# A change to a kernel

A Trainium2 kernel in Tile for eight cores. Each change is traced through the code before it is run; then its result is given, and at the end why.

## The inputs

From the reference program:

~~~python
kernel_name = 'mk_adaln_d1_jaxref_r4_0b277d'
~~~

The reference program's inputs, by name, type and shape, before any split over the cores:

~~~text
L0_attn_x: bfloat16 [2, 2048, 256]
L0_attn_W_q: bfloat16 [256, 256]
L0_attn_b_q: bfloat16 [256]
L0_attn_W_k: bfloat16 [256, 256]
L0_attn_b_k: bfloat16 [256]
L0_attn_W_v: bfloat16 [256, 256]
L0_attn_b_v: bfloat16 [256]
L0_attn_W_o: bfloat16 [256, 256]
L0_attn_b_o: bfloat16 [256]
L0_attn_W_s: bfloat16 [256, 256]
L0_ffn_router_w: bfloat16 [256, 8]
L0_ffn_router_b: bfloat16 [8]
L0_ffn_w1: bfloat16 [8, 256, 1024]
L0_ffn_b1: bfloat16 [8, 1024]
L0_ffn_w2: bfloat16 [8, 1024, 256]
L0_ffn_b2: bfloat16 [8, 256]
L0_c: bfloat16 [2, 256]
L0_wmod: bfloat16 [256, 1536]
~~~

## The kernel

This version passes the check below. Parts that the changes do not touch are left out, as marked.

~~~python
import concourse.bass as bass
import concourse.tile as tile
from concourse import mybir
from concourse.masks import make_identity
from concourse.libnrt import PhysicalAddress, get_dma_mask_from_physical, logical_to_physical_core_id
from concourse.kernels.custom_comms.mesh import tile_mesh_alltoall_device, tile_mesh_allgather_device
BF = mybir.dt.bfloat16
HF = mybir.dt.float16
F32 = mybir.dt.float32
I32 = mybir.dt.int32
U32 = mybir.dt.uint32
A = mybir.AluOpType
ACT = mybir.ActivationFunctionType
X = mybir.AxisListType.X
GRP = [list(range(8))]
CENTER = 4.0
OFF = 4.0
NS = 512
RN = 512 ** 0.5
WARM = 14
FORCE = 0.5
ROUNDS = 5
NP = 4
n4 = 4 // NP
def input_shard_spec():
    hd = ("core_b", "hbm")
    return {
        "L0_attn_W_s": (None, hd),
        "L0_attn_W_k": (None, hd),
        "L0_attn_W_v": (None, hd),
        "L0_attn_b_k": (hd,),
    }
def kernel(tc, ins, outs):
    nc = tc.nc
    out = outs[0]
    ins = {k: v[tuple(slice(None) for _ in v.shape)] for k, v in ins.items()}
    x = ins["L0_attn_x"]
    pid = nc.partition_id()
    bat = pid // 4
    st = tc.sbuf_pool(name="static", bufs=1)
    with st as st, nc.allow_non_contiguous_dma("small strided loads"), nc.allow_low_precision("bf16 compute"):
        body(tc, nc, ins, out, x, pid, bat, st)
def body(tc, nc, ins, out, x, pid, bat, st):
    V, S, G, T, SP = nc.vector, nc.scalar, nc.gpsimd, nc.tensor, nc.sync
    def tl(shape, dt, name):
        return st.tile(shape, dt, name=name)
# ... lines 47 to 54 left out
    S.dma_start(out=cTb[:, :, 0], in_=ins["L0_c"][bass.ds(bat, 1), :].rearrange("b (kt k) -> k (b kt)", k=128))
    cT = tl([128, 2, 2], BF, "cT")
    wmod = tl([128, 2, 1536], BF, "wmod")
# ... lines 58 to 62 left out
    S.dma_start(out=ws[:], in_=ins["L0_attn_W_s"].rearrange("(kt k) n -> k kt n", k=128))
    wk = tl([128, 2, 64], BF, "wk")
    G.dma_start(out=wk[:], in_=ins["L0_attn_W_k"].rearrange("(kt k) n -> k kt n", k=128))
# ... lines 66 to 74 left out
    ET = mybir.EngineType
# ... lines 76 to 79 left out
    identb = tl([128, 128], BF, "identb")
    G.tensor_copy(out=identb[:], in_=identf[:])
    identh = tl([128, 128], HF, "identh")
    G.tensor_copy(out=identh[:], in_=identf[:])
# ... lines 84 to 117 left out
    QT = tl([128, 4, 512], HF, "QT")
    KT = tl([128, 4, 512], HF, "KT")
# ... lines 120 to 123 left out
    recv = tl([128, 4, 8, 64], HF, "recv")
    modr = tl([128, 1024], F32, "modr")
    x1 = tl([128, 4, 256], F32, "x1")
    def silu(dst, src, shape, nm):
        e = tl(shape, F32, nm + "_e")
        S.activation(out=e[:], in_=src, func=ACT.Exp, scale=-1.0)
        V.tensor_scalar(out=e[:], in0=e[:], scalar1=1.0, scalar2=None, op0=A.add)
        V.reciprocal(out=e[:], in_=e[:])
        V.tensor_tensor(out=dst, in0=src, in1=e[:], op=A.mult)
    ap = tc.alloc_tile_pool(name="ap", bufs=1, space=bass.MemoryType.PSUM)
    asb = tc.alloc_tile_pool(name="asb", bufs=2)
    def ps2(name):
        return ap.tile([128, 2, 512], F32, name=name, tag="s", bufs=3)
    mp = [ap, 1]
    def misc(shape, dt, name):
        return mp[0].tile(shape, dt, name=name, tag="misc", bufs=mp[1])
    def accb(shape, dt, name):
        return ap.tile(shape, dt, name=name, tag="acc", bufs=1)
    pw = misc([128, 512], F32, "pw")
    def keep_warm(n):
        for _ in range(n):
            T.matmul(pw[:], lhsT=warm[:, 0:128], rhs=warm[:], start=True, stop=True)
    scb = tl([128, 2, 1], HF, "scb")
    sc2 = tl([128, 2, 2], HF, "sc2")
# ... lines 148 to 152 left out
    def bn(i):
        st6 = asb.tile([128, 4, 6], F32, name="st6")
        for jj in range(4):
            V.bn_stats(out=st6[:, jj, :], in_=x_sb[:, jj, i, :])
            yield
        for jj in range(4):
            V.bn_aggr(out=mv[:, i, jj, :], in_=st6[:, jj, :])
        yield
    def run(*gens):
        for g in gens:
            for _ in g:
                pass
    def nrsqrt(y, v, shape, nm, iters):
        t = asb.tile(shape, F32, name=nm + "t", tag=nm + "t")
        V.tensor_scalar(out=t[:].bitcast(I32), in0=v.bitcast(I32), scalar1=1, scalar2=None, op0=A.logical_shift_right)
        V.tensor_scalar(out=y.bitcast(I32), in0=t[:].bitcast(I32), scalar1=-1.0, scalar2=1597463007.0, op0=A.mult, op1=A.add)
        for _ in range(iters):
            V.scalar_tensor_tensor(out=t[:], in0=v, scalar=0.5, in1=y, op0=A.mult, op1=A.mult)
            V.tensor_tensor(out=t[:], in0=t[:], in1=y, op=A.mult)
            V.scalar_tensor_tensor(out=y, in0=t[:], scalar=-1.5, in1=y, op0=A.add, op1=A.mult)
    def rst(i, n):
        if i < 2:
            S.activation(out=rstd[:, i:i + n, :], in_=mv[:, i:i + n, :, 1], func=ACT.Sqrt, bias=epsb[:])
            yield
            V.reciprocal(out=rstd[:, i:i + n, :], in_=rstd[:, i:i + n, :])
        else:
            ve = asb.tile([128, n, 4], F32, name="ve4")
            V.tensor_scalar(out=ve[:], in0=mv[:, i:i + n, :, 1], scalar1=1e-5, scalar2=None, op0=A.add)
            nrsqrt(rstd[:, i:i + n, :], ve[:], [128, n, 4], "ln1", 2)
        V.scalar_tensor_tensor(out=nmr[:, i:i + n, :], in0=mv[:, i:i + n, :, 0], scalar=-1.0, in1=rstd[:, i:i + n, :], op0=A.mult, op1=A.mult)
        yield
    def xnorm(i, jj, eng):
        if eng is S:
            S.activation(out=xn[:, i, jj, :], in_=x_sb[:, jj, i, :], func=ACT.Identity, scale=rstd[:, i, jj:jj + 1], bias=nmr[:, i, jj:jj + 1])
        else:
            eng.tensor_scalar(out=xn[:, i, jj, :], in0=x_sb[:, jj, i, :], scalar1=mv[:, i, jj, 0:1], scalar2=rstd[:, i, jj:jj + 1], op0=A.subtract, op1=A.mult)
    def prep(i):
        run(bn(i), rst(i, 1))
        for jj in range(4):
            xnorm(i, jj, V)
    def qproj(i, pq):
        for kt in range(2):
            T.matmul(pq, lhsT=wqx[:, kt, :], rhs=hT[:, kt, i, :], start=kt == 0, stop=kt == 1)
            if kt == 0:
                yield
        qo = QT0[:, i, :].rearrange("p (s q j) -> p j s q", s=8, j=4)
        V.tensor_scalar(out=qo, in0=pq.rearrange("p (j s q) -> p j s q", s=8, j=4), scalar1=bqc[:], scalar2=None, op0=A.add)
    def kproj(i, pk):
        for kt in range(2):
            T.matmul(pk, lhsT=wkv[:, kt, 0:128], rhs=hT[:, kt, i, :], start=kt == 0, stop=kt == 1)
        S.activation(out=KT[:, i, :], in_=pk, func=ACT.Identity, bias=bkc[:])
    def vmm(i):
        pv = ps2("pv")
        pvv = pv[:].rearrange("p a (b c) -> p (a b) c", b=2)
        for jj in range(4):
            for kt in range(2):
                T.matmul(pvv[:, jj, 0:192], lhsT=hT[:, kt, i, jj * 128:(jj + 1) * 128], rhs=wkv[:, kt, :], start=kt == 0, stop=kt == 1)
        return pvv
    def vxevac(i, pvv):
        S.copy(out=Vx[:, 4 * i:4 * i + 4, :, 0:16], in_=pvv[:, :, 128:192].rearrange("p t (h d) -> p t h d", h=4))
    def qshift(i, getp):
        pz = getp([128, 512], F32, "pz")
        T.matmul(pz[:], lhsT=Mb[:], rhs=QT0[:, i, :], start=True, stop=True)
        P = asb.tile([128, 512], HF, name="P")
        V.scalar_tensor_tensor(out=P[:], in0=pz[:], scalar=1.0 / 64, in1=QT0[:, i, :], op0=A.mult, op1=A.mult)
        yield
        pe2 = getp([128, 4, 16], F32, "pe2")
        for qt in range(4):
            T.matmul(pe2[:, qt, 0:4], lhsT=P[:, qt * 128:(qt + 1) * 128], rhs=onesS[:], start=True, stop=True)
            T.matmul(pe2[:, qt, 4:12], lhsT=QT0[:, i, qt * 128:(qt + 1) * 128], rhs=kb8[:], start=True, stop=True)
        m16 = asb.tile([128, 4, 8], F32, name="m16")
        V.tensor_copy(out=m16[:], in_=pe2[:, :, 4:12])
        va = asb.tile([128, 4, 4], F32, name="va")
        V.tensor_tensor(out=va[:], in0=m16[:, :, 0:4], in1=m16[:, :, 0:4], op=A.mult)
        V.scalar_tensor_tensor(out=va[:], in0=pe2[:, :, 0:4], scalar=64.0, in1=va[:], op0=A.mult, op1=A.subtract)
        V.tensor_scalar(out=va[:], in0=va[:], scalar1=1e-12, scalar2=1e30, op0=A.max, op1=A.min)
        y = asb.tile([128, 4, 4], F32, name="y_")
        if i == 0:
            S.activation(out=y[:], in_=va[:], func=ACT.Sqrt)
        else:
            nrsqrt(y[:], va[:], [128, 4, 4], "sd", 1)
        V.scalar_tensor_tensor(out=m16[:, :, 0:4], in0=m16[:, :, 0:4], scalar=-OFF, in1=m16[:, :, 4:8], op0=A.add, op1=A.add)
        if i == 0:
            V.scalar_tensor_tensor(out=sh[:, :, :, 16], in0=y[:], scalar=-CENTER, in1=m16[:, :, 0:4], op0=A.mult, op1=A.subtract)
        else:
            V.scalar_tensor_tensor(out=y[:], in0=y[:], scalar=CENTER, in1=va[:], op0=A.mult, op1=A.mult)
            V.tensor_tensor(out=sh[:, :, :, 16], in0=y[:], in1=m16[:, :, 0:4], op=A.subtract)
        yield
        yield 0
        psh = getp([128, 512], F32, "psh")
        for qt in range(4):
            T.matmul(psh[:, qt * 128:(qt + 1) * 128], lhsT=sh[:, qt, :, :].rearrange("p h c -> p (h c)"), rhs=identh[:], start=True, stop=True)
        V.tensor_tensor(out=QT[:, i, :], in0=psh[:], in1=QT0[:, i, :], op=A.add)
    def kvfill(i):
        pt = misc([128, 2, 512], HF, "ptf")
        for jj in range(4):
            for kt in range(2):
                T.transpose(pt[:, kt, jj * 128:(jj + 1) * 128], xn[:, i, jj, kt * 128:(kt + 1) * 128], identh[:])
        for kt in range(2):
            V.tensor_scalar(out=hT[:, kt, i, :], in0=pt[:, kt, :], scalar1=sacol[:, 2 + kt:3 + kt], scalar2=sacol[:, kt:kt + 1], op0=A.mult, op1=A.add)
        yield
        pk = misc([128, 512], F32, "pkf")
        for kt in range(2):
            T.matmul(pk[:], lhsT=wkv[:, kt, 0:128], rhs=hT[:, kt, i, :], start=kt == 0, stop=kt == 1)
        V.tensor_scalar(out=KT[:, i, :], in0=pk[:], scalar1=bkc[:], scalar2=None, op0=A.add)
        yield
        pv = misc([128, 4, 64], F32, "pvf")
        for jj in range(4):
            for kt in range(2):
                T.matmul(pv[:, jj, :], lhsT=hT[:, kt, i, jj * 128:(jj + 1) * 128], rhs=wkv[:, kt, 128:192], start=kt == 0, stop=kt == 1)
        V.tensor_copy(out=Vx[:, 4 * i:4 * i + 4, :, 0:16], in_=pv[:].rearrange("p t (h d) -> p t h d", h=4))
        yield
    steps = [(i, kt) for i in range(4) for kt in range(16)]
    pes = {}
    accs = {}
    ahead = [0]
    def qk(t):
        while ahead[0] <= min(t, 127):
            s, hp = divmod(ahead[0], 2)
            ahead[0] += 1
            i, kt = steps[s]
            ps = ps2("ps")
            for hh in range(2):
                r = slice(64 * hp + 32 * hh, 64 * hp + 32 * hh + 32)
                T.matmul(ps[:, hh, :], lhsT=KT[r, kt // 4, (kt % 4) * 128:(kt % 4) * 128 + 128], rhs=QT[r, i, :], start=True, stop=True)
            pe = asb.tile([128, 2, 512], BF, name="pe", tag="pe", bufs=8)
            S.activation(out=pe[:], in_=ps[:], func=ACT.Exp)
            pes.setdefault(s, []).append(pe)
    wqT = tl([128, 2, 256], HF, "wqT")
    wqx = tl([128, 2, 128], HF, "wqx")
    bqc = tl([128, 1], F32, "bqc")
    bkc = tl([128, 1], F32, "bkc")
    wsf = [wsx[:, ct, :, :].rearrange("p h d -> p (h d)") for ct in range(2)]
    if True:
        keep_warm(WARM)
        run(bn(0))
        silu(scb[:], cTb[:], [128, 2, 1], "sb1")
        S.activation(out=nmr[0:1, 3, 0:1], in_=epsb[0:1, :], func=ACT.Sqrt)
        ptr = ps2("ptr")
        ptrb = ptr[:].rearrange("p a b -> p (a b)").bitcast(BF)[:, 0:512].rearrange("p (a b) -> p a b", a=2)
        for kt in range(2):
            for mt in range(2):
                T.transpose(ptrb[:, mt, kt * 128:(kt + 1) * 128], wq[:, kt, mt * 128:(mt + 1) * 128], identb[:])
        psm = accb([128, 4], F32, "psm")
        for m in range(4):
            for kt in range(2):
                T.matmul(psm[:, m:m + 1], lhsT=wmod[:, kt, m * 128:(m + 1) * 128], rhs=scb[:, kt, :], start=kt == 0, stop=kt == 1)
        G.tensor_copy(out=brow[:, :, 0:16], in_=bkr[:].rearrange("p (h d) -> p h d", h=4))
        G.tensor_copy(out=wsx[:, :, :, 0:16], in_=ws[:].rearrange("p k (h d) -> p k h d", h=4))
        G.tensor_copy(out=wkv[:, :, 0:128].rearrange("p k (h d) -> p k h d", h=4)[:, :, :, 0:16],
                      in_=wk[:].rearrange("p k (h d) -> p k h d", h=4))
        G.tensor_copy(out=wkv[:, :, 128:192], in_=wv[:])
# ... lines 305 to 310 left out
        for jj in range(4):
            xnorm(0, jj, S if jj % 2 else V)
        V.tensor_copy(out=sacol[:, 0:2], in_=psm[:, 0:2])
        V.tensor_scalar(out=sacol[:, 2:4], in0=psm[:, 2:4], scalar1=1.0, scalar2=None, op0=A.add)
        for kt in range(2):
            G.tensor_scalar(out=wkd[:, kt, :], in0=wkv[:, kt, 0:128], scalar1=sacol[:, 2 + kt:3 + kt], scalar2=RN, op0=A.mult, op1=A.mult)
        G.tensor_copy(out=sah[:], in_=sacol[:, 0:2])
        S.copy(out=wqT[:], in_=ptrb)
        keep_warm(2)
        pt0 = [ps2("pt0")[:, 0, 0:256].bitcast(HF), accb([128, 256], F32, "pt0")[:].bitcast(HF)]
        for kt in range(2):
# ... lines 322 to 326 left out
        S.activation(out=hT[:, 0, 0, :], in_=pt0[0], func=ACT.Identity, scale=sacol[:, 2:3], bias=sacol[:, 0:1])
        V.tensor_scalar(out=hT[:, 1, 0, :], in0=pt0[1], scalar1=sacol[:, 3:4], scalar2=sacol[:, 1:2], op0=A.mult, op1=A.add)
# ... lines 329 to 336 left out
        for kt in range(2):
            T.matmul(psw[0:1, 1, 128:256], lhsT=sah[:, kt:kt + 1], rhs=wkv[:, kt, 0:128], start=kt == 0, stop=kt == 1)
        S.mul(out=wqx[:], in_=psw[:, 0, 0:256].rearrange("p (a b) -> p a b", a=2), mul=0.25)
        S.mul(out=bqc[:], in_=psw[:, 1, 0:1], mul=0.25)
        V.tensor_scalar(out=pm[:], in0=pi[:], scalar1=31, scalar2=None, op0=A.bitwise_and)
        V.tensor_scalar(out=e16[:], in0=pm[:], scalar1=16.0, scalar2=None, op0=A.is_equal)
        V.tensor_tensor(out=bkc[:], in0=psw[:, 1, 1:2], in1=e16[:], op=A.add)
        V.tensor_scalar(out=kb8[:, 4:8], in0=maskB[:], scalar1=psw[:, 1, 1:2], scalar2=None, op0=A.mult)
        V.tensor_scalar(out=krow[:], in0=psw[0:1, 1, 128:256], scalar1=RN, scalar2=None, op0=A.mult)
# ... lines 346 to 350 left out
        S.copy(out=Kx[:, 0:4, :], in_=pv0[:, :, 0:128])
# ... lines 352 to 354 left out
        for kt in range(2):
            T.matmul(pm2[:, 0:128], lhsT=wkd[:, kt, :], rhs=wkd[:, kt, :], start=kt == 0, stop=False)
        T.matmul(pm2[:, 0:128], lhsT=krow[:], rhs=krow[:], start=False, stop=False)
        for t in range(nt):
            T.matmul(pm2[:, 0:128], lhsT=Kx[:, t, :], rhs=Kx[:, t, :], start=False, stop=t == nt - 1)
        T.matmul(pm2[:, 128:129], lhsT=krow[:], rhs=rone[:], start=True, stop=False)
        for t in range(nt):
            T.matmul(pm2[:, 128:129], lhsT=Kx[:, t, :], rhs=Vx[:, t, 0, 16:17], start=False, stop=t == nt - 1)
        V.tensor_tensor(out=Mb[:], in0=pm2[:, 0:128], in1=maskA[:], op=A.mult)
        V.tensor_scalar(out=kb8[:, 0:4], in0=maskB[:], scalar1=pm2[:, 128:129], scalar2=0.5 / NS, op0=A.mult, op1=A.mult)
        next(r1)
        xnorm(1, 1, G)
        xnorm(1, 3, G)
        g0 = qshift(0, lambda sh_, dt, nm: accb(sh_, dt, nm))
        next(g0)
        kproj(0, p0[:, 1, :])
        xnorm(1, 0, V)
        next(g0)
        keep_warm(5)
        xnorm(1, 2, V)
        run(g0)
        kv1 = kvfill(1)
        next(kv1)
        silu(sc2[:], cT[:], [128, 2, 2], "sb2")
        qk(2)
        next(kv1)
        prep(2)
        pg = tl([128, 1], I32, "pg")
        V.tensor_scalar(out=pg[:], in0=pi[:], scalar1=15, scalar2=None, op0=A.bitwise_and)
        gcol = tl([128, 1], F32, "gcol")
        V.tensor_scalar(out=gcol[:], in0=pg[:], scalar1=1.0, scalar2=None, op0=A.add)
        iof = tl([128, 128], F32, "iof")
        G.iota(iof[:], [[1, 128]], base=0, channel_multiplier=0, allow_small_or_imprecise_dtypes=True)
        ioh = tl([128, 128], HF, "ioh")
        G.tensor_copy(out=ioh[:], in_=iof[:])
        maskG = tl([128, 16], HF, "maskG")
        V.tensor_scalar(out=maskG[:], in0=iof[:, 1:17], scalar1=gcol[:], scalar2=None, op0=A.is_equal)
    manual.__exit__(None, None, None)
    SP.dma_start(out=wmod[:, :, 512:1536], in_=wmr[:, :, 512:1536])
    xresb = tl([128, 4, 256], BF, "xresb")
    for b in range(2):
        xo = x[b, :, :].rearrange("(s p i) d -> s p i d", s=8, i=4)
        SP.dma_start(out=xresb[64 * b:64 * b + 64, :, :], in_=xo[bass.ds(pid, 1), :, :, :].rearrange("o p i d -> (o p) i d"))
    allo = tl([128, NP, 8, n4 * 256], BF, "allo")
    wo = tl([128, 4, 256], BF, "wo")
    G.memset(wo[:], 0.0)
    for h in range(4):
        SP.dma_start(out=wo[32 * h:32 * h + 16, :, :], in_=ins["L0_attn_W_o"].rearrange("(g h d) n -> h d g n", g=4, h=4)[h, :, :, :])
    won = tl([128, 2, 256], BF, "won")
    SP.dma_start(out=won[:], in_=ins["L0_attn_W_o"].rearrange("(kt k) n -> k kt n", k=128))
    bvc = tl([128, 2], BF, "bvc")
    SP.dma_start(out=bvc[:], in_=ins["L0_attn_b_v"].rearrange("(kt k) -> k kt", k=128))
    bor = tl([1, 256], BF, "bor")
    SP.dma_start(out=bor[:], in_=ins["L0_attn_b_o"].unsqueeze(0))
    rw = tl([128, 2, 8], BF, "rw")
    SP.dma_start(out=rw[:], in_=ins["L0_ffn_router_w"].rearrange("(kt k) e -> k kt e", k=128))
    rwf = tl([128, 2, 8], F32, "rwf")
    rb = tl([1, 8], BF, "rb")
    SP.dma_start(out=rb[:], in_=ins["L0_ffn_router_b"].unsqueeze(0))
    rbf = tl([1, 8], F32, "rbf")
    G.tensor_copy(out=rwf[:], in_=rw[:])
    G.tensor_copy(out=rbf[:], in_=rb[:])
    b1r = tl([64, 128], BF, "b1r")
    SP.dma_start(out=b1r[:], in_=ins["L0_ffn_b1"].rearrange("e (m k) -> (e m) k", k=128))
    b2 = tl([128, 8, 256], BF, "b2")
    SP.dma_start(out=b2[:], in_=ins["L0_ffn_b2"].unsqueeze(0).to_broadcast([128, 8, 256]))
    w1 = tl([128, 8, 2, 1024], BF, "w1")
    w2 = tl([128, 8, 8, 256], BF, "w2")
    for e in range(8):
        SP.dma_start(out=w1[:, e, :, :], in_=ins["L0_ffn_w1"][e, :, :].rearrange("(kt k) f -> k kt f", k=128))
# ... lines 425 to 431 left out
    off = tl([128, 4, 8], F32, "off")
    oh = hT[:].rearrange("p k i (c t) -> p (k i c) t", c=4).rearrange("p (i e) t -> p i e t", i=4)
    ohT = xx[:, 0:2, :, :].rearrange("p a b d -> p (a b d)").rearrange("p (e i t) -> p e i t", e=8, i=4)
    xg = xx[:, 2, :, :].rearrange("p b d -> p (b d)").rearrange("p (k e t) -> p k e t", k=2, e=8)
    y = xx[:, 3, :, :]
    thrc8 = tl([128, 8], F32, "thrc8")
    def modstage():
        yield
        scx = tl([128, 2, 2, 64], HF, "scx")
        for b in range(2):
            for kt in range(2):
                V.tensor_copy(out=scx[:, kt, b, :], in_=sc2[:, b, kt:kt + 1].to_broadcast([128, 64]))
        for n in range(1, 3):
            pmd = misc([128, 512], F32, "pmd")
            for kt in range(2):
                T.matmul(pmd[:], lhsT=scx[:, kt, :, :].rearrange("p b t -> p (b t)"), rhs=wmod[:, kt, n * 512:(n + 1) * 512], start=kt == 0, stop=kt == 1)
                if kt == 0:
                    yield
            V.tensor_copy(out=modr[:, (n - 1) * 512:n * 512], in_=pmd[:])
            yield
        for idx in (0, 3):
            g = modr[:, idx * 256:(idx + 1) * 256]
            sgn = asb.tile([128, 256], F32, name="hn")
            G.tensor_scalar(out=sgn[:], in0=g, scalar1=0.0, scalar2=2.0, op0=A.is_ge, op1=A.mult)
            G.tensor_scalar(out=sgn[:], in0=sgn[:], scalar1=-1.0, scalar2=None, op0=A.add)
            G.tensor_tensor(out=g, in0=g, in1=sgn[:], op=A.mult)
            G.tensor_scalar(out=g, in0=g, scalar1=0.25, scalar2=None, op0=A.max)
            G.tensor_tensor(out=g, in0=g, in1=sgn[:], op=A.mult)
        G.tensor_scalar(out=modr[:, 512:768], in0=modr[:, 512:768], scalar1=1.0, scalar2=None, op0=A.add)
        pb = misc([128, 256], F32, "pb")
        for kt in range(2):
            T.matmul(pb[0:1, :], lhsT=bvc[:, kt:kt + 1], rhs=won[:, kt, :], start=kt == 0, stop=kt == 1)
        bo2 = tl([1, 256], BF, "bo2")
        V.tensor_tensor(out=bo2[:], in0=pb[0:1, :], in1=bor[:], op=A.add)
        SP.dma_start(out=wo[16:17, 0, :], in_=bo2[:])
        yield
    def routergen():
        pcol = misc([128, 2, 2, 2], F32, "pcol")
        for w, c0 in ((0, 768), (1, 1024)):
            for k2 in range(2):
                for kt in range(2):
                    T.matmul(pcol[:, w, k2, :], lhsT=wmod[:, kt, c0 + k2 * 128:c0 + k2 * 128 + 128], rhs=sc2[:, :, kt], start=kt == 0, stop=kt == 1)
        sbc = tl([128, 2, 2], F32, "sbc")
        V.tensor_copy(out=sbc[:], in_=pcol[:, 0, :, :])
        cbc = tl([128, 2, 2], F32, "cbc")
        V.tensor_scalar(out=cbc[:], in0=pcol[:, 1, :, :], scalar1=1.0, scalar2=None, op0=A.add)
        for kt in range(2):
            for b in range(2):
                V.tensor_scalar(out=rwc[:, kt, b, :], in0=rwf[:, kt, :], scalar1=cbc[:, kt, b:b + 1], scalar2=None, op0=A.mult)
        yield
        yield
        pk2 = misc([128, 2, 8], F32, "pk2")
        for b in range(2):
            r = slice(64 * b, 64 * b + 64)
            for kt in range(2):
                T.matmul(pk2[r, 0, :], lhsT=onesf[:, 0:64], rhs=rwc[:, kt, b, :], start=kt == 0, stop=kt == 1)
            yield
            for kt in range(2):
                T.matmul(pk2[r, 1, :], lhsT=sbc[:, kt, b:b + 1].to_broadcast([128, 64]), rhs=rwf[:, kt, :], start=kt == 0, stop=False)
            T.matmul(pk2[r, 1, :], lhsT=onesf[0:1, 0:64], rhs=rbf[:], start=False, stop=True)
            yield
        V.tensor_copy(out=cs[:], in_=pk2[:, 0, :])
        V.tensor_copy(out=kk[:], in_=pk2[:, 1, :])
        yield
    rwc = tl([128, 2, 2, 8], F32, "rwc")
    cs = tl([128, 8], F32, "cs")
    kk = tl([128, 8], F32, "kk")
    def b1gen():
        pb1 = misc([128, 64], BF, "pb1")
        T.transpose(pb1[:], b1r[:], identb[0:64, 0:64])
        V.tensor_copy(out=b1[:], in_=pb1[:])
        yield
    ga, sbm, cbm, gb = modr[:, 0:256], modr[:, 256:512], modr[:, 512:768], modr[:, 768:1024]
    def own(i, last=False, cand=False):
        pa = misc([128, 256], F32, "pa")
        for b in range(2):
            for hg in range(4):
                T.matmul(pa[64 * b:64 * b + 64, :], lhsT=recv[:, i, 4 * b + hg, :], rhs=wo[:, hg, :], start=hg == 0, stop=hg == 3)
        t1 = asb.tile([128, 256], F32, name="t1")
        V.tensor_tensor(out=t1[:], in0=pa[:], in1=ga, op=A.mult)
        V.tensor_tensor(out=x1[:, i, :], in0=t1[:], in1=xresb[:, i, :], op=A.add)
        st6 = asb.tile([128, 6], F32, name="st6b")
        V.bn_stats(out=st6[:], in_=x1[:, i, :])
        yield
        pht = misc([128, 2, 128], F32, "pht")
        for kt in range(2):
            T.transpose(pht[:, kt, :], x1[:, i, kt * 128:(kt + 1) * 128], identf[:])
        hnT = asb.tile([128, 2, 128], F32, name="hnT")
        if last:
            S.copy(out=hnT[:], in_=pht[:])
        else:
            V.tensor_copy(out=hnT[:], in_=pht[:])
        mv2 = asb.tile([128, 2], F32, name="mv2")
        V.bn_aggr(out=mv2[:], in_=st6[:])
        nmu = asb.tile([128, 1], F32, name="nmu")
        V.tensor_scalar(out=nmu[:], in0=mv2[:, 0:1], scalar1=-1.0, scalar2=None, op0=A.mult)
        rs2 = asb.tile([128, 1], F32, name="rs2")
        G.tensor_scalar(out=rs2[:], in0=mv2[:, 1:2], scalar1=1e-5, scalar2=None, op0=A.add)
        G.tensor_tensor(out=rs2[:], in0=rs2[:], in1=mhalf[:], op=A.pow)
        if last:
            nmr2 = asb.tile([128, 1], F32, name="nmr2")
            G.tensor_tensor(out=nmr2[:], in0=nmu[:], in1=rs2[:], op=A.mult)
        yield
        pl = misc([128, 8], F32, "pl")
        for b in range(2):
            for kt in range(2):
                T.matmul(pl[64 * b:64 * b + 64, :], lhsT=hnT[:, kt, 64 * b:64 * b + 64], rhs=rwc[:, kt, b, :], start=kt == 0, stop=kt == 1)
        lg = asb.tile([128, 8], F32, name="lg")
        V.scalar_tensor_tensor(out=lg[:], in0=cs[:], scalar=nmu[:], in1=pl[:], op0=A.mult, op1=A.add)
        V.scalar_tensor_tensor(out=lg[:], in0=lg[:], scalar=rs2[:], in1=kk[:], op0=A.mult, op1=A.add)
        mx = asb.tile([128, 1], F32, name="mx")
        V.tensor_reduce(out=mx[:], in_=lg[:], axis=X, op=A.max, negate=True)
        hn = asb.tile([128, 256], F32, name="hn")
        if last:
            S.activation(out=hn[:], in_=x1[:, i, :], func=ACT.Identity, scale=rs2[:], bias=nmr2[:])
        else:
            V.tensor_scalar(out=hn[:], in0=x1[:, i, :], scalar1=nmu[:], scalar2=rs2[:], op0=A.add, op1=A.mult)
        G.tensor_tensor(out=hn[:], in0=hn[:], in1=cbm, op=A.mult)
        G.tensor_tensor(out=h2[:, i, :], in0=hn[:], in1=sbm, op=A.add)
        yield
        if not last:
            yield 0
        ex = asb.tile([128, 8], F32, name="ex")
        se = asb.tile([128, 1], F32, name="se")
        S.activation(out=ex[:], in_=lg[:], func=ACT.Exp, bias=mx[:], accum_out=se[:])
        if cand:
            V.scalar_tensor_tensor(out=mc[:, i, :], in0=thrc8[:], scalar=se[:], in1=ex[:], op0=A.mult, op1=A.is_le)
        V.reciprocal(out=se[:], in_=se[:])
        if cand:
            V.tensor_scalar(out=off[:, i, :], in0=mc[:, i, :], scalar1=-1000.0, scalar2=1000.0, op0=A.mult, op1=A.add)
        exr = asb.tile([128, 8, 16], F32, name="exr")
        V.tensor_scalar(out=exr[:], in0=ex[:].unsqueeze(2).to_broadcast([128, 8, 16]), scalar1=se[:], scalar2=None, op0=A.mult)
# ... lines 564 to 578 left out
    def vrange():
        vm4 = asb.tile([128, 2, 4], F32, name="vm4")
        for i in range(4):
            vv = Vx[:, 4 * i:4 * i + 4, :, 0:16].rearrange("p t h d -> p (t h) d")
            V.tensor_reduce(out=vm4[:, 0, i:i + 1], in_=vv, axis=mybir.AxisListType.XY, op=A.max)
            V.tensor_reduce(out=vm4[:, 1, i:i + 1], in_=vv, axis=mybir.AxisListType.XY, op=A.min)
        vm = asb.tile([128, 2], F32, name="vm")
        V.tensor_reduce(out=vm[:, 0:1], in_=vm4[:, 0, :], axis=X, op=A.max)
        V.tensor_reduce(out=vm[:, 1:2], in_=vm4[:, 1, :], axis=X, op=A.min)
        V.tensor_scalar(out=okc[:, 8:9], in0=vm[:, 0:1], scalar1=300.0, scalar2=16.0, op0=A.is_le, op1=A.mult)
        V.tensor_scalar(out=okc[:, 9:10], in0=vm[:, 1:2], scalar1=-300.0, scalar2=16.0, op0=A.is_ge, op1=A.mult)
        yield
# ... lines 591 to 594 left out
    G.affine_select(out=tri[:], in_=tri[:], pattern=[[1, 128]], base=0, channel_multiplier=-1, compare_op=A.is_gt, fill=0.0)
    onesh = tl([128, 128], HF, "onesh")
    G.memset(onesh[:], 1.0)
    def search(lo, nt, rounds, nm="s", eng=None):
        V.memset(lo, 0.0)
        thr = tl([128, 1], F32, nm + "thr")
        V.tensor_scalar(out=thr[:], in0=gcol[:], scalar1=1.0 / 16, scalar2=None, op0=A.mult)
# ... lines 602 to 604 left out
        for rnd in range(rounds):
            step /= 16.0
            cmp_ = asb.tile([128, 512], BF, name="cmp_", bufs=1)
            cnt = asb.tile([128, 1], HF, name="cnt")
            scv = sc[:, 0:nt, :].rearrange("p i t -> p (i t)")
            if eng is S:
                S.activation(out=cmp_[:, 0:nt * 128], in_=scv, func=ACT.Sign, scale=-1.0, bias=thr[:], accum_out=cnt[:])
            else:
                V.tensor_scalar(out=cmp_[:, 0:nt * 128], in0=scv, scalar1=thr[:], scalar2=None, op0=A.is_ge, op1=A.add, accum_out=cnt[:])
            yield
            pc = misc([128, 16], F32, "pc")
            T.matmul(pc[:], lhsT=cnt[:].to_broadcast([128, 128]), rhs=maskG[:], start=True, stop=True)
            tb = asb.tile([128, 1], F32, name="tb")
            V.scalar_tensor_tensor(out=tb[:], in0=gcol[:], scalar=step / 16.0, in1=lo, op0=A.mult, op1=A.add)
            ge = asb.tile([128, 16], F32, name="ge")
            n = asb.tile([128, 1], F32, name="n")
            V.tensor_scalar(out=ge[:], in0=pc[:], scalar1=1024.0 * nt - 1024.0 if eng is S else 512.0, scalar2=None, op0=A.is_le if eng is S else A.is_ge, op1=A.add, accum_out=n[:])
            V.scalar_tensor_tensor(out=thr[:], in0=n[:], scalar=step, in1=tb[:], op0=A.mult, op1=A.add)
            V.scalar_tensor_tensor(out=lo, in0=n[:], scalar=step, in1=lo, op0=A.mult, op1=A.add)
            if eng is S:
                yield
    def normalize(i, acc):
        at = asb.tile([128, 16, 32], F32, name="at", bufs=1)
        V.transpose(out=at[:].rearrange("p k c -> p (k c)"), in_=acc[:])
        rl = asb.tile([128, 16], F32, name="rl")
        V.reciprocal(out=rl[:], in_=at[:, :, 16])
        jk = asb.tile([128, 16], F32, name="jk")
        V.tensor_scalar(out=jk[:], in0=at[:, :, 16], scalar1=1e-32, scalar2=None, op0=A.is_ge, op1=A.add, accum_out=okc[:, 2 * i:2 * i + 1])
        an = asb.tile([128, 16, 32], HF, name="an", bufs=1)
        V.tensor_tensor(out=an[:], in0=at[:], in1=rl[:].unsqueeze(2).to_broadcast([128, 16, 32]), op=A.mult)
        V.tensor_scalar(out=jk[:], in0=at[:, :, 16], scalar1=1e36, scalar2=None, op0=A.is_le, op1=A.add, accum_out=okc[:, 2 * i + 1:2 * i + 2])
        V.transpose(out=outn[:, i, :, :].rearrange("p s q -> p (s q)"), in_=an[:].rearrange("p k c -> p (k c)"))
    def av(s):
        i, kt = steps[s]
        if kt == 0:
            accs[i] = accb([128, 512], F32, "acc")
        pe = pes.pop(s)
        for h in range(4):
            T.matmul(accs[i][32 * h:32 * h + 32, :], lhsT=Vx[:, kt, h, :], rhs=pe[h // 2][:, h % 2, :], start=kt == 0, stop=kt == 15)
        if kt == 15:
            normalize(i, accs[i])
            tile_mesh_alltoall_device(tc, recv[:, i, :, :], outn[:, i, :, :], replica_groups=GRP)
    def qnext(i):
        pq = misc([128, 512], F32, "pqn")
        yield from qproj(i, pq[:])
        yield
        yield from qshift(i, misc)
        yield
    def first():
        m, a, b, c, q = modstage(), kvfill(2), kvfill(3), kv1, qnext(1)
        for n, g in enumerate((c, q, q, a, a, a, b, b, b, q, q)):
            r = next(g)
            if n == 3:
                prep(3)
            yield r
        yield from q
        yield from m
    from itertools import chain
    loc = tl([128, 1], F32, "loc")
    def candsearch():
        yield from search(loc[:], 3, 3, "c")
        V.tensor_scalar(out=loc[:], in0=loc[:], scalar1=1.0 - 2.0 ** -20, scalar2=None, op0=A.mult)
        tile_mesh_allgather_device(tc, thrc8[:].unsqueeze(2), loc[:], "R p f -> S p R f", replica_groups=GRP)
        yield
    fill = {0: chain(first(), b1gen(), qnext(2), routergen()), 26: chain(qnext(3), vrange()),
            27: own(0), 39: own(1), 52: own(2), 60: candsearch()}
    order = {mybir.EngineType.PE, mybir.EngineType.Activation, mybir.EngineType.Pool}
    with tc.manual_schedule(engines=order):
        active = []
        for s in range(64):
            qk(2 * s + 4)
            if s in fill:
                active.append(fill[s])
            if s == 63:
                for g in active:
                    for _ in g:
                        pass
            av(s)
            if s % 16 or not s:
                for g in list(active):
                    r = next(g, "end")
                    if r == "end":
                        active.remove(g)
                    elif r is None:
                        break
    def onehot(i, eng):
        pp = misc([128, 8], F32, "pp")
        T.matmul(pp[:], lhsT=tri[:], rhs=mc[:, i, :], start=True, stop=i == 0)
        for j in range(i):
            T.matmul(pp[:], lhsT=onesh[:], rhs=mc[:, j, :], start=False, stop=j == i - 1)
        posf = asb.tile([128, 8], F32, name="posf")
        V.tensor_tensor(out=posf[:], in0=pp[:], in1=off[:, i, :], op=A.add)
        for e in range(8):
            one = eng.tensor_scalar(out=oh[:, i, e, :], in0=ioh[:], scalar1=posf[:, e:e + 1], scalar2=None, op0=A.is_equal)
            if e == 0 and eng is G:
                tc.stamp_issue_order_token(one.ins, tc.last_collective.token)
    def cands(a, b):
        V.tensor_tensor(out=mc[:, a:b, :], in0=sco[:, a:b, :], in1=thrc8[:].unsqueeze(1).to_broadcast([128, b - a, 8]), op=A.is_ge)
        V.tensor_scalar(out=off[:, a:b, :], in0=mc[:, a:b, :], scalar1=-1000.0, scalar2=1000.0, op0=A.mult, op1=A.add)
    ap.release()
    tp = tc.alloc_tile_pool(name="tp", bufs=1, space=bass.MemoryType.PSUM)
    mp[:] = [tp, 2]
    def bank(shape, dt, name):
        return tp.tile(shape, dt, name=name, tag="bank", bufs=5)
    pgs = [[bank([128, 512], F32, "pgs") for _ in range(2)] for _ in range(2)]
    def gather(i, g):
        for kt in range(2):
            T.matmul(pgs[g][kt][:], lhsT=h2[:, i, kt * 128:(kt + 1) * 128], rhs=oh[:, i, 4 * g:4 * g + 4, :].rearrange("p e t -> p (e t)"), start=i == 0, stop=i == 3)
    def busy(n):
        pb = tp.tile([128, 512], F32, name="pb_", tag="py", bufs=1)
        for _ in range(n):
            T.matmul(pb[:], lhsT=warm[:, 0:128], rhs=warm[:], start=True, stop=True)
    def slots(i, early=False):
        ptt = tp.tile([128, 8, 128], HF, name="ptt", tag="py", bufs=1) if early else misc([128, 8, 128], HF, "ptt")
        for e in range(8):
            T.transpose(ptt[:, e, :], oh[:, i, e, :], identh[:])
        S.copy(out=ohT[:, :, i, :], in_=ptt[:])
    sch = tl([128, 4, 8, 2], HF, "sch")
    def halves(a, b, eng):
        eng.tensor_copy(out=sch[:, a:b, :, 0], in_=sco[:, a:b, :])
        eng.tensor_tensor(out=sch[:, a:b, :, 1], in0=sco[:, a:b, :], in1=sch[:, a:b, :, 0], op=A.subtract)
    def slotscores(k, tiles):
        for e in range(8):
            for i in tiles:
                T.matmul(Gs[:, k, e, :], lhsT=oh[:, i, e, :], rhs=sch[:, i, e, :], start=i == tiles[0], stop=i == tiles[-1])
    def xcopy(g, kt, eng):
        o, p = xg[:, kt, 4 * g:4 * g + 4, :], pgs[g][kt][:].rearrange("p (e t) -> p e t", e=4)
        if eng is S:
            S.copy(out=o, in_=p)
        else:
            V.tensor_copy(out=o, in_=p)
    with tc.manual_schedule(engines={mybir.EngineType.PE, mybir.EngineType.DVE, mybir.EngineType.Activation, mybir.EngineType.Pool}):
        o3 = own(3, True, True)
        srch = search(ls[:, 0:1], 4, ROUNDS, eng=S)
        halves(0, 3, G)
        busy(5)
        cands(0, 3)
        onehot(2, G)
        onehot(0, V)
        onehot(1, V)
        next(srch)
        busy(3)
        gather(0, 0)
        next(o3)
        gather(0, 1)
        gather(1, 0)
        gather(1, 1)
        next(o3)
        next(o3)
        gather(2, 0)
        gather(2, 1)
        next(o3)
        slots(0, True)
        onehot(3, V)
        next(o3)
        halves(3, 4, G)
        Gs = misc([128, 2, 8, 2], F32, "Gs")
        slotscores(0, (0, 1, 2))
        gather(3, 0)
        xcopy(0, 0, S)
        xcopy(0, 1, V)
        gather(3, 1)
        xcopy(1, 0, S)
        xcopy(1, 1, S)
        def alarms():
            pn = misc([128, 8], F32, "pn")
            for i in range(4):
                T.matmul(pn[:], lhsT=onesh[:], rhs=mc[:, i, :], start=i == 0, stop=i == 3)
            ovj = asb.tile([128, 10], F32, name="ovj")
            ov = asb.tile([128, 2], F32, name="ov")
            V.tensor_scalar(out=ovj[:, 0:8], in0=pn[:], scalar1=128.0, scalar2=None, op0=A.is_gt, op1=A.add, accum_out=ov[:, 0:1])
            V.tensor_scalar(out=ovj[:], in0=okc[:], scalar1=15.5, scalar2=None, op0=A.is_le, op1=A.add, accum_out=ov[:, 1:2])
            yield
            pal = misc([128, 2], F32, "pal")
            T.matmul(pal[:], lhsT=onesf[:], rhs=ov[:], start=True, stop=True)
            V.tensor_reduce(out=ls[:, 1:2], in_=pal[:], axis=X, op=A.add)
            yield
        alm = alarms()
        h1s = {}
        def hid(e, mid=lambda: None):
# ... lines 785 to 787 left out
            for m in range(8):
                if m == 4:
                    mid()
                for kt in range(2):
                    T.matmul(phs[m // 4][:, m % 4, :], lhsT=w1[:, e, kt, m * 128:(m + 1) * 128], rhs=xg[:, kt, e, :], start=kt == 0, stop=kt == 1)
            for m in (0, 4, 1, 5, 2, 6, 3, 7):
                bm = b1[:, e * 8 + m:e * 8 + m + 1]
                if m >= 4:
                    V.tensor_scalar(out=h1s[e][1][:, m - 4, :], in0=phs[m // 4][:, m % 4, :], scalar1=bm, scalar2=0.0, op0=A.add, op1=A.max)
                else:
                    S.activation(out=h1s[e][0][:, m, :], in_=phs[m // 4][:, m % 4, :], func=ACT.Relu, bias=bm)
        def outp(e):
            if e == 7:
                py = misc([128, 256], F32, "py7")
                for m in range(8):
                    T.matmul(py[:], lhsT=h1s[e][m // 4][:, m % 4, :], rhs=w2[:, e, m, :], start=m == 0, stop=m == 7)
                V.scalar_tensor_tensor(out=ysc[:, e, :], in0=py[:], scalar=gsb[:, e:e + 1], in1=y[:, e, :], op0=A.mult, op1=A.add)
                return
            py = tp.tile([128, 256], F32, name="py", tag="py", bufs=1)
            for m in range(8):
                T.matmul(py[:], lhsT=h1s[e][m // 4][:, m % 4, :], rhs=w2[:, e, m, :], start=m == 0, stop=m == 7)
            V.tensor_tensor(out=y[:, e, :], in0=py[:], in1=b2[:, e, :], op=A.add)
        fin = wmod[:, 1, 512:1536].rearrange("p (i d) -> p i d", i=4)
        ysc = wmod[:].rearrange("p a b -> p (a b)")[:, 0:2048].bitcast(HF).rearrange("p (e d) -> p e d", e=8)
        gsb = tl([128, 8], F32, "gsb")
        gsl = tl([128, 8], F32, "gsl")
        def scale(e, eng):
            if eng is S:
                S.activation(out=ysc[:, e, :], in_=y[:, e, :], func=ACT.Copy, scale=gsb[:, e:e + 1])
            else:
                eng.tensor_scalar(out=ysc[:, e, :], in0=y[:, e, :], scalar1=gsb[:, e:e + 1], scalar2=None, op0=A.mult)
        def gates():
            V.tensor_tensor(out=gsb[:], in0=gsl[:], in1=thr82[:, :, 0], op=A.is_ge)
            V.tensor_tensor(out=gsb[:], in0=gsb[:], in1=gsl[:], op=A.mult)
        G0 = 5
        searching = [True]
        def advance():
            if searching[0] and next(srch, "end") == "end":
                searching[0] = False
                tile_mesh_allgather_device(tc, thr82[:], ls[:], "R p f -> S p R f", replica_groups=GRP)
        def rnd():
            advance()
            advance()
# ... lines 831 to 833 left out
        V.tensor_reduce(out=gsl[:], in_=Gs[:].rearrange("p k e j -> p e k j"), axis=mybir.AxisListType.XY, op=A.add)
        for e in range(8):
# ... lines 836 to 840 left out
            if e in (1, 2):
                next(alm)
            if e == G0:
                gates()
# ... lines 845 to 847 left out
                scale(5, G)
            elif e == 6:
                for k in range(3):
                    scale(k, S)
                scale(e, V)
        alf = asb.tile([128, 1], F32, name="alf")
        V.tensor_reduce(out=alf[:], in_=thr82[:, :, 1], axis=X, op=A.max)
        ali = tl([128, 1], I32, "ali")
        V.tensor_scalar(out=ali[:], in0=alf[:], scalar1=FORCE, scalar2=None, op0=A.is_gt)
        for i in range(4):
# ... lines 858 to 860 left out
            t2 = asb.tile([128, 256], F32, name="t1")
            V.tensor_tensor(out=t2[:], in0=pf, in1=gb, op=A.mult)
            V.tensor_tensor(out=fin[:, i, :], in0=t2[:], in1=x1[:, i, :], op=A.add)
    def slow():
        mx4 = asb.tile([128, 2], F32, name="mx4")
        mq = tp.tile([128, 512], F32, name="mq", tag="py", bufs=1)
        for i in range(4):
            for h in range(4):
                r = slice(32 * h, 32 * h + 32)
                for qt in range(4):
                    for kb in range(4):
                        pm_ = bank([128, 512], F32, "pm_")
                        T.matmul(pm_[:], lhsT=QT0[r, i, qt * 128:(qt + 1) * 128], rhs=KT[r, kb, :], start=True, stop=True)
                        V.tensor_reduce(out=mx4[:, min(kb, 1):min(kb, 1) + 1], in_=pm_[:], axis=X, op=A.max)
                        if kb:
                            V.tensor_tensor(out=mx4[:, 0:1], in0=mx4[:, 0:1], in1=mx4[:, 1:2], op=A.max)
                    V.tensor_scalar(out=sh[:, qt, h, 16:17], in0=mx4[:, 0:1], scalar1=-1.0, scalar2=None, op0=A.mult)
            psh = misc([128, 512], F32, "psh")
            for qt in range(4):
                T.matmul(psh[:, qt * 128:(qt + 1) * 128], lhsT=sh[:, qt, :, :].rearrange("p h c -> p (h c)"), rhs=identh[:], start=True, stop=True)
            V.tensor_tensor(out=QT[:, i, :], in0=psh[:], in1=QT0[:, i, :], op=A.add)
            for kt in range(16):
                pe = [asb.tile([128, 2, 512], BF, name="pe", tag="pe", bufs=8) for _ in range(2)]
                for h in range(4):
                    r = slice(32 * h, 32 * h + 32)
                    ps = bank([128, 512], F32, "ps")
                    T.matmul(ps[:], lhsT=KT[r, kt // 4, (kt % 4) * 128:(kt % 4) * 128 + 128], rhs=QT[r, i, :], start=True, stop=True)
                    S.activation(out=pe[h // 2][:, h % 2, :], in_=ps[:], func=ACT.Exp)
                for h in range(4):
                    T.matmul(mq[32 * h:32 * h + 32, :], lhsT=Vx[:, kt, h, :], rhs=pe[h // 2][:, h % 2, :], start=kt == 0, stop=kt == 15)
            normalize(i, mq)
            tile_mesh_alltoall_device(tc, recv[:, i, :, :], outn[:, i, :, :], replica_groups=GRP)
            for _ in own(i, True):
                pass
        for _ in search(ls[:, 0:1], 4, ROUNDS, "q"):
            pass
        tile_mesh_allgather_device(tc, thr82[:], ls[:], "R p f -> S p R f", replica_groups=GRP)
        gt = asb.tile([128, 4, 8], F32, name="gt", bufs=1)
        V.tensor_tensor(out=gt[:], in0=sco[:], in1=thr82[:, :, 0].unsqueeze(1).to_broadcast([128, 4, 8]), op=A.is_ge)
        gtf = asb.tile([128, 4, 8], F32, name="gtf")
        V.tensor_tensor(out=gtf[:], in0=gt[:], in1=sco[:], op=A.mult)
# ... lines 902 to 905 left out
        for i in range(4):
            pht = misc([128, 2, 128], HF, "pht2")
            for kt in range(2):
                T.transpose(pht[:, kt, :], h2[:, i, kt * 128:(kt + 1) * 128], identh[:])
            V.tensor_copy(out=h2T, in_=pht[:])
            V.memset(acc_, 0.0)
            for e in range(8):
# ... lines 913 to 917 left out
                py = tp.tile([128, 256], F32, name="py", tag="py", bufs=1)
# ... lines 919 to 921 left out
                V.scalar_tensor_tensor(out=acc_, in0=t3, scalar=gtf[:, i, e:e + 1], in1=acc_, op0=A.mult, op1=A.add)
            V.tensor_tensor(out=acc_, in0=acc_, in1=gb, op=A.mult)
            V.tensor_tensor(out=fin[:, i, :], in0=acc_, in1=x1[:, i, :], op=A.add)
    def write(k):
        for b in range(2):
            ov = out[b, :, :].rearrange("(s p k i) d -> k p s (i d)", s=8, p=64, k=NP)
            (SP if b else S).dma_start(out=ov[k, :, :, :], in_=allo[64 * b:64 * b + 64, k, :, :])
    def deliver():
        with tc.collective(replica_groups=GRP, shared_outs=[allo[:]], sems=NP + 1) as cc:
# ... lines 931 to 959 left out
~~~

## The check

Each version is built for the chip and then run in the instruction-level simulator with its race detector on. The run must end, and the outputs must be finite and agree with the reference within bounds. A version can fail by a data race, a semaphore race, a deadlock, NaN or inf, wrong values, a read of memory that it has not written, or a refusal by the build. The simulator fills memory that was never written with NaN and refuses most reads of bytes that still belong to an earlier tile. Tile gives a tile its slot at its first write; tiles of one tag take their slots in the order in which the code first writes them, while other ready work may be reordered; a deadlock over slots is found when the kernel is built.

## Change 1, to the kernel above

~~~diff
--- before.py
+++ after.py
@@ -194,7 +194,7 @@
         for kt in range(2):
             T.matmul(pq, lhsT=wqx[:, kt, :], rhs=hT[:, kt, i, :], start=kt == 0, stop=kt == 1)
             if kt == 0:
-                yield
+                yield 1
         qo = QT0[:, i, :].rearrange("p (s q j) -> p j s q", s=8, j=4)
         V.tensor_scalar(out=qo, in0=pq.rearrange("p (j s q) -> p j s q", s=8, j=4), scalar1=bqc[:], scalar2=None, op0=A.add)
     def kproj(i, pk):
@@ -275,7 +275,7 @@
             for hh in range(2):
                 r = slice(64 * hp + 32 * hh, 64 * hp + 32 * hh + 32)
                 T.matmul(ps[:, hh, :], lhsT=KT[r, kt // 4, (kt % 4) * 128:(kt % 4) * 128 + 128], rhs=QT[r, i, :], start=True, stop=True)
-            pe = asb.tile([128, 2, 512], BF, name="pe", tag="pe", bufs=8)
+            pe = asb.tile([128, 2, 512], BF, name="pe", tag="pe", bufs=6)
             S.activation(out=pe[:], in_=ps[:], func=ACT.Exp)
             pes.setdefault(s, []).append(pe)
     wqT = tl([128, 2, 256], HF, "wqT")
@@ -400,6 +400,7 @@
     G.memset(wo[:], 0.0)
     for h in range(4):
         SP.dma_start(out=wo[32 * h:32 * h + 16, :, :], in_=ins["L0_attn_W_o"].rearrange("(g h d) n -> h d g n", g=4, h=4)[h, :, :, :])
+    wog = tl([128, 2, 4, 256], HF, "wog")
     won = tl([128, 2, 256], BF, "won")
     SP.dma_start(out=won[:], in_=ins["L0_attn_W_o"].rearrange("(kt k) n -> k kt n", k=128))
     bvc = tl([128, 2], BF, "bvc")
@@ -449,8 +450,14 @@
                     yield
             V.tensor_copy(out=modr[:, (n - 1) * 512:n * 512], in_=pmd[:])
             yield
-        for idx in (0, 3):
-            g = modr[:, idx * 256:(idx + 1) * 256]
+        pga = misc([128, 2, 256], F32, "pga")
+        for b in range(2):
+            for kt in range(2):
+                T.matmul(pga[:, b, :], lhsT=sc2[:, b, kt:kt + 1].to_broadcast([128, 128]), rhs=wmod[:, kt, 512:768], start=kt == 0, stop=kt == 1)
+        gaf = x1[:, 2:4, :]
+        V.tensor_copy(out=gaf, in_=pga[:])
+        yield
+        for g in (gaf[:, 0, :], gaf[:, 1, :], modr[:, 768:1024]):
             sgn = asb.tile([128, 256], F32, name="hn")
             G.tensor_scalar(out=sgn[:], in0=g, scalar1=0.0, scalar2=2.0, op0=A.is_ge, op1=A.mult)
             G.tensor_scalar(out=sgn[:], in0=sgn[:], scalar1=-1.0, scalar2=None, op0=A.add)
@@ -464,6 +471,9 @@
         bo2 = tl([1, 256], BF, "bo2")
         V.tensor_tensor(out=bo2[:], in0=pb[0:1, :], in1=bor[:], op=A.add)
         SP.dma_start(out=wo[16:17, 0, :], in_=bo2[:])
+        for b in range(2):
+            for hg in range(4):
+                G.tensor_tensor(out=wog[:, b, hg, :], in0=wo[:, hg, :], in1=gaf[:, b, :], op=A.mult)
         yield
     def routergen():
         pcol = misc([128, 2, 2, 2], F32, "pcol")
@@ -501,17 +511,19 @@
         T.transpose(pb1[:], b1r[:], identb[0:64, 0:64])
         V.tensor_copy(out=b1[:], in_=pb1[:])
         yield
-    ga, sbm, cbm, gb = modr[:, 0:256], modr[:, 256:512], modr[:, 512:768], modr[:, 768:1024]
+    sbm, cbm, gb = modr[:, 256:512], modr[:, 512:768], modr[:, 768:1024]
     def own(i, last=False, cand=False):
         pa = misc([128, 256], F32, "pa")
+        T.matmul(pa[:], lhsT=identb[:], rhs=xresb[:, i, :], start=True, stop=False)
         for b in range(2):
             for hg in range(4):
-                T.matmul(pa[64 * b:64 * b + 64, :], lhsT=recv[:, i, 4 * b + hg, :], rhs=wo[:, hg, :], start=hg == 0, stop=hg == 3)
-        t1 = asb.tile([128, 256], F32, name="t1")
-        V.tensor_tensor(out=t1[:], in0=pa[:], in1=ga, op=A.mult)
-        V.tensor_tensor(out=x1[:, i, :], in0=t1[:], in1=xresb[:, i, :], op=A.add)
+                T.matmul(pa[64 * b:64 * b + 64, :], lhsT=recv[:, i, 4 * b + hg, :], rhs=wog[:, b, hg, :], start=False, stop=hg == 3)
         st6 = asb.tile([128, 6], F32, name="st6b")
-        V.bn_stats(out=st6[:], in_=x1[:, i, :])
+        V.bn_stats(out=st6[:], in_=pa[:])
+        if last:
+            S.copy(out=x1[:, i, :], in_=pa[:])
+        else:
+            V.tensor_copy(out=x1[:, i, :], in_=pa[:])
         yield
         pht = misc([128, 2, 128], F32, "pht")
         for kt in range(2):
@@ -651,14 +663,13 @@
         yield from qshift(i, misc)
         yield
     def first():
-        m, a, b, c, q = modstage(), kvfill(2), kvfill(3), kv1, qnext(1)
+        a, b, c, q = kvfill(2), kvfill(3), kv1, qnext(1)
         for n, g in enumerate((c, q, q, a, a, a, b, b, b, q, q)):
             r = next(g)
             if n == 3:
                 prep(3)
             yield r
         yield from q
-        yield from m
     from itertools import chain
     loc = tl([128, 1], F32, "loc")
     def candsearch():
@@ -666,7 +677,7 @@
         V.tensor_scalar(out=loc[:], in0=loc[:], scalar1=1.0 - 2.0 ** -20, scalar2=None, op0=A.mult)
         tile_mesh_allgather_device(tc, thrc8[:].unsqueeze(2), loc[:], "R p f -> S p R f", replica_groups=GRP)
         yield
-    fill = {0: chain(first(), b1gen(), qnext(2), routergen()), 26: chain(qnext(3), vrange()),
+    fill = {0: chain(first(), qnext(2), modstage(), b1gen(), routergen()), 26: chain(qnext(3), vrange()),
             27: own(0), 39: own(1), 52: own(2), 60: candsearch()}
     order = {mybir.EngineType.PE, mybir.EngineType.Activation, mybir.EngineType.Pool}
     with tc.manual_schedule(engines=order):
@@ -685,6 +696,10 @@
                     r = next(g, "end")
                     if r == "end":
                         active.remove(g)
+                    elif r == 1:
+                        active.remove(g)
+                        active.insert(0, g)
+                        break
                     elif r is None:
                         break
     def onehot(i, eng):
@@ -694,9 +709,14 @@
             T.matmul(pp[:], lhsT=onesh[:], rhs=mc[:, j, :], start=False, stop=j == i - 1)
         posf = asb.tile([128, 8], F32, name="posf")
         V.tensor_tensor(out=posf[:], in0=pp[:], in1=off[:, i, :], op=A.add)
+        if eng is V:
+            for k in range(0, 8, 4):
+                V.tensor_tensor(out=oh[:, i, k:k + 4, :], in0=ioh[:].unsqueeze(1).to_broadcast([128, 4, 128]),
+                                in1=posf[:, k:k + 4].unsqueeze(2).to_broadcast([128, 4, 128]), op=A.is_equal)
+            return
         for e in range(8):
             one = eng.tensor_scalar(out=oh[:, i, e, :], in0=ioh[:], scalar1=posf[:, e:e + 1], scalar2=None, op0=A.is_equal)
-            if e == 0 and eng is G:
+            if e == 0:
                 tc.stamp_issue_order_token(one.ins, tc.last_collective.token)
     def cands(a, b):
         V.tensor_tensor(out=mc[:, a:b, :], in0=sco[:, a:b, :], in1=thrc8[:].unsqueeze(1).to_broadcast([128, b - a, 8]), op=A.is_ge)
@@ -727,8 +747,8 @@
         for e in range(8):
             for i in tiles:
                 T.matmul(Gs[:, k, e, :], lhsT=oh[:, i, e, :], rhs=sch[:, i, e, :], start=i == tiles[0], stop=i == tiles[-1])
-    def xcopy(g, kt, eng):
-        o, p = xg[:, kt, 4 * g:4 * g + 4, :], pgs[g][kt][:].rearrange("p (e t) -> p e t", e=4)
+    def xcopy(g, kt, eng, a=0, n=4):
+        o, p = xg[:, kt, 4 * g + a:4 * g + a + n, :], pgs[g][kt][:].rearrange("p (e t) -> p e t", e=4)[:, a:a + n, :]
         if eng is S:
             S.copy(out=o, in_=p)
         else:
@@ -744,12 +764,12 @@
         onehot(1, V)
         next(srch)
         busy(3)
+        next(o3)
         gather(0, 0)
+        gather(0, 1)
         next(o3)
-        gather(0, 1)
         gather(1, 0)
         gather(1, 1)
-        next(o3)
         next(o3)
         gather(2, 0)
         gather(2, 1)
@@ -758,14 +778,16 @@
         onehot(3, V)
         next(o3)
         halves(3, 4, G)
+        gather(3, 0)
         Gs = misc([128, 2, 8, 2], F32, "Gs")
-        slotscores(0, (0, 1, 2))
-        gather(3, 0)
-        xcopy(0, 0, S)
-        xcopy(0, 1, V)
+        xcopy(0, 0, S, 0, 2)
+        xcopy(0, 1, V, 0, 2)
+        xcopy(0, 0, S, 2, 2)
+        xcopy(0, 1, V, 2, 2)
         gather(3, 1)
         xcopy(1, 0, S)
         xcopy(1, 1, S)
+        slotscores(0, (0, 1, 2))
         def alarms():
             pn = misc([128, 8], F32, "pn")
             for i in range(4):
@@ -880,7 +902,7 @@
                 T.matmul(psh[:, qt * 128:(qt + 1) * 128], lhsT=sh[:, qt, :, :].rearrange("p h c -> p (h c)"), rhs=identh[:], start=True, stop=True)
             V.tensor_tensor(out=QT[:, i, :], in0=psh[:], in1=QT0[:, i, :], op=A.add)
             for kt in range(16):
-                pe = [asb.tile([128, 2, 512], BF, name="pe", tag="pe", bufs=8) for _ in range(2)]
+                pe = [asb.tile([128, 2, 512], BF, name="pe", tag="pe", bufs=6) for _ in range(2)]
                 for h in range(4):
                     r = slice(32 * h, 32 * h + 32)
                     ps = bank([128, 512], F32, "ps")
~~~

### Trace

1. The diff, in order.
 - `qproj` yields 1 instead of None, with `pq` half accumulated.
 - Tag `pe` goes from 8 to 6 buffers, in `qk` and in `slow`.
 - New static `wog`, [128,2,4,256] HF.
 - `modstage` gains `pga` (tag misc, one bank) and puts the clamped gate in `gaf = x1[:, 2:4, :]`. G then multiplies `wo` by it into `wog`.
 - `own` seeds `pa` with the residual through `identb`, accumulates `recv` times `wog`, takes `bn_stats` from `pa` and copies `pa` to `x1`.
 - `modstage` moves after `qnext(2)` in `fill[0]`, and the loop moves a generator that yields 1 to the front.
 - `onehot` on V becomes two broadcast `tensor_tensor` calls. `xcopy` takes a slice.
 - The gathers, `next(o3)` and `slotscores` change order.

2. Tag `pe`: can six slots deadlock? `qk(2 * s + 4)` issues tiles 0 to 2s+4, which is 2s+5 tiles, and av(0) to av(s-1) have consumed 2s. At s=0, `qk(2)` gave 3 and `qk(4)` makes 5 live. At s=30 there are 65 issued and 60 consumed. At s=63 the cap of 127 gives 128 issued and 126 consumed. At most five are live, and in `slow` a trip allocates two. Six slots hold them.

3. Space. `wog` costs 2·4·256·2 = 4096 bytes per partition. A `pe` tile is 2·512·2 = 2048 bytes, and two fewer give back 4096. Tag `t1` stays for `t2`. The net printed growth is zero, and `pga` at 2·256·4 = 2048 bytes fits the misc bank.

4. The schedule: `misc` has one buffer here, so can another generator claim it while `pq`, `pmd` or `pk2` is open? The trips skip s=16, 32 and 48. `first` takes s=0 to 10 (c,q,q,a,a,a,b,b,b,q,q), its `yield 0` falls at s=11, and `psh` at s=12. `qnext(2)` runs `pq` at s=13 and 14, `pz` at 15, `pe2` at 17, `yield 0` at 18 and `psh` at 19. `modstage` starts at s=20, has `pmd` at 21–22 and 23–24, `pga` at 25, and the gate work with `wog` at 26. `b1gen` is at 27, and `routergen` runs 28 to 35, with `pk2` open from 30 to 35.
 All of these yields from s=20 are None, so the loop breaks and `chain(qnext(3), vrange())`, appended at 26, does not run. It starts at s=36, when the first chain ends. Its `yield 1` moves it to position 0, where it already is, and 37 closes `pq`. No other misc tile comes between. The yield 1 inside `first` passes through `yield r` while that chain is alone.

5. Are the operands on time? `QT[:, 1]` is written at s=12 and needed by `qk(32)` at s=14. `QT[:, 2]` comes at 19, needed at 30. `QT[:, 3]` comes at 41 (after `yield 0` at 40), needed at `qk(96)`, s=46. `KT` block 2 is emitted at s=4, needed at 6; block 3 at s=7, needed at 10.

6. `own` and `candsearch`. The chain is one trip longer because of `pga`. Could `own(2)` reach its `yield 0` at s≥60 and let `candsearch` read its scores early? `own(0)` has `pa` at 40, runs again from 43, and yields 0 at 45, where `own(1)` does `pa`. Lines 564 to 578 are left out; five bare `next(o3)` calls show at least two yields after the softmax starts. With those two, `own(0)` ends at 49, `own(1)` yields 0 at 51 and ends at 54, and `own(2)` starts at 54 and yields 0 at 57. `own(2)` ends at 60, just as `candsearch` is appended, and s=63 drains in list order. The margin holds on the printed count.

7. `pga`: `sc2[:, b, kt:kt+1].to_broadcast([128, 128])` has the same (b, kt) indexing as `scx`. HF against BF is the mix of the existing `pmd` matmul, and the broadcast lhsT is that of `cnt`. The start of b=1 clears bits over the bank; the Trainium skill's PSUM page says bits and not data, and b=0 is finished by then. Columns 512:768 of `wmod` are what `modr[:, 0:256]` held.

8. `gaf` aliases `x1[:, 2:4, :]`. Who overwrites it? `own(2)` and `own(3)`, after the G reads in program order; Tile tracks that write after read. The clamp loop covers both batches and `modr[:, 768:1024]`. The printed code has no other use of `ga`.

9. `wog` reads `wo`: a memset covers all partitions, DMAs fill 16 rows per head, and the bias row arrives by `SP.dma_start(out=wo[16:17, 0, :], in_=bo2[:])`, written above the G products. Tile makes G wait for that DMA. The chain G, SP, V, PE `pb` contains nothing waiting on G's later work. The bias was formerly multiplied by `ga` inside `pa`, and row 16 of `wog` now carries it so. All operands are SBUF, legal for G.

10. `pa` accumulation: does the seed survive? The identity matmul with `start=True` writes 128 partitions by 256 columns and sets those bits. The eight later matmuls have `start=False` and add into halves 0:64 and 64:128. None clears. They use K=128, so no two row tiles share the bank. Each half ends with `stop` at hg=3. `xresb` is filled for both halves by DMA, and identity times BF is exact in fp32. The sum is x + ga·(attention), as before; the HF rounding of `wog` is about 2^-11 relative.

11. `V.bn_stats` on `pa` has one PSUM input of 256 values. With `last`, `S.copy` reads the same bank from another engine, the collision pair on the PSUM page. Both name the same tile, and Tile serializes same-bank accesses of two engines in a tensor, so this closes.

12. `onehot` on V: `ioh` [128,4,128] by stride 0 against `posf` [128,4,1] broadcast, output `oh[:, i, k:k+4, :]`, k=0 and 4. All eight experts are covered; HF integers to 127 compare exactly with fp32, and 1000-offset entries never match. The token is still stamped on the G path, `onehot(2, G)`.

13. Tail order: `next(o3)` stands five times in both versions. The gathers still run i=0,1,2,3 per bank pair, so `start=i == 0` comes first, and (3,0) and (3,1) precede their `xcopy`. The slices 0:2 and 2:4 cover four experts of group 0. `Gs` is first written later, but no misc tile is first written between its old and new place; `pn` and the search follow. `pa` now precedes `gather(0, 0)` on PE and waits for `recv[3]`, whose exchange was issued in av(63) and needs no later matmul.

14. Weighing. `hid`, part of `own` and `deliver` are not fully visible, and none of the changed names appears needed there beyond what is printed. The riskiest new access is the seeded `pa`, closed by `start=False` on all `recv` matmuls after a full-width start; next is the `gaf` alias, closed by the tracked dependency. No fault was found on the printed lines, so the forecast is a pass.

Verdict before the run: it passes the check (chance of passing: 85 in 100).

### Result

The version passed the check.

## Why change 1 passed

A near version deadlocked:

~~~text
concourse.bass_interp.DeadlockException: Deadlock detected!
Tile psh_1154 (needed by I-1155, InstMatmult from kernel.py::244) is waiting for a slot of tag 'misc' of pool 'ap' (bufs=1); all of that tag's slots are held by pqn_1138.
If the tiles on a line above must be live at the same time, raise bufs= for their tag or give some of them another tag.
Core 0, ins I-1156, InstMatmult from kernel.py::244 deadlocked waiting for instruction I-1155, InstMatmult from kernel.py::244 to start in instruction I-1156
Core 0, ins I-1157, InstMatmult from kernel.py::244 deadlocked waiting for instruction I-1156, InstMatmult from kernel.py::244 to start in instruction I-1157
[cut]
~~~

From that version to this one:

~~~diff
--- before.py
+++ after.py
@@ -195,5 +195,5 @@
             T.matmul(pq, lhsT=wqx[:, kt, :], rhs=hT[:, kt, i, :], start=kt == 0, stop=kt == 1)
             if kt == 0:
-                yield
+                yield 1
         qo = QT0[:, i, :].rearrange("p (s q j) -> p j s q", s=8, j=4)
         V.tensor_scalar(out=qo, in0=pq.rearrange("p (j s q) -> p j s q", s=8, j=4), scalar1=bqc[:], scalar2=None, op0=A.add)
@@ -455,5 +455,5 @@
             for kt in range(2):
                 T.matmul(pga[:, b, :], lhsT=sc2[:, b, kt:kt + 1].to_broadcast([128, 128]), rhs=wmod[:, kt, 512:768], start=kt == 0, stop=kt == 1)
-        gaf = asb.tile([128, 16, 32], F32, name="at", bufs=1)[:].rearrange("p (b k) c -> p b (k c)", b=2)
+        gaf = x1[:, 2:4, :]
         V.tensor_copy(out=gaf, in_=pga[:])
         yield
@@ -664,5 +664,5 @@
         yield
     def first():
-        m, a, b, c, q = modstage(), kvfill(2), kvfill(3), kv1, qnext(1)
+        a, b, c, q = kvfill(2), kvfill(3), kv1, qnext(1)
         for n, g in enumerate((c, q, q, a, a, a, b, b, b, q, q)):
             r = next(g)
@@ -671,5 +671,4 @@
             yield r
         yield from q
-        yield from m
     from itertools import chain
     loc = tl([128, 1], F32, "loc")
@@ -679,5 +678,5 @@
         tile_mesh_allgather_device(tc, thrc8[:].unsqueeze(2), loc[:], "R p f -> S p R f", replica_groups=GRP)
         yield
-    fill = {0: chain(first(), b1gen(), qnext(2), routergen()), 26: chain(qnext(3), vrange()),
+    fill = {0: chain(first(), qnext(2), modstage(), b1gen(), routergen()), 26: chain(qnext(3), vrange()),
             27: own(0), 39: own(1), 52: own(2), 60: candsearch()}
     order = {mybir.EngineType.PE, mybir.EngineType.Activation, mybir.EngineType.Pool}
@@ -698,4 +697,8 @@
                     if r == "end":
                         active.remove(g)
+                    elif r == 1:
+                        active.remove(g)
+                        active.insert(0, g)
+                        break
                     elif r is None:
                         break
~~~

The fragile place is the single `misc` slot, `bufs=mp[1]` with `mp = [ap, 1]`. `qproj` yields between its two matmuls, so `pqn` stays open across a trip, while PE follows the traced order.

Tracing the near version: `first()` carried `modstage`, and `qnext(2)` stood behind it. Then `qnext(2)` has `pqn` at s=22, `pz` at 24, `pe2` at 25 and reaches `yield 0` at s=26, the trip that appends `chain(qnext(3), vrange())`. The loop goes on to `qnext(3)`, which writes its `pqn`, yields None and breaks. At s=27 the first chain goes first and emits `psh`; its matmuls precede the second `pq` matmul that would let `pqn` go. That is the message: `psh_1154` waits for the slot held by `pqn_1138`.

Here `chain(first(), qnext(2), modstage(), b1gen(), routergen())` moves that `yield 0` to s=18, with no other generator active. From s=20 to 35 the first chain yields only None, so `qnext(3)` starts at 36 and closes `pqn` at 37.

On these counts `yield 1` with `active.insert(0, g)` moves nothing. In the old order it would let `qnext(3)` close `pqn` at s=27; not run. The rule comes from the message and the code.

On a chip. No chip run of this version is shown, and a pass in the simulator leaves that open.

The trace in hindsight. Step 4 decided it: it asked whether another generator can claim `misc` while `pq` is open, and closed that with the trip order. The recount agrees: `yield 0` at 11, 18 and 40, `pk2` open from 30 to 35, and `qnext(3)` at 36. Step 2's five live tiles and step 5's deadlines also hold.

Step 14 ranked the seeded `pa` as the riskiest access; the near run points to the `misc` slot instead. Step 6 rested on left-out lines of `own` for its margin at s=60. The pass settles that doubt, the `gaf` alias and the `pa` seed for the simulator only.

To carry over. When generators sharing a one-slot PSUM tag are reordered, tabulate by trip which one holds an open tile at each yield, and check that a yield which lets the next generator run cannot leave that tile open ahead of another first write of the same tag on the same ordered engine.
